# A change to a kernel

A Trainium2 kernel in Tile for eight cores. Each change is traced through the code before it is run; then its result is given, and at the end why.

## The inputs

From the reference program:

~~~python
kernel_name = 'mk_cond_resid_d4_seqx_r8_66fecd'
~~~

The reference program's inputs, by name, type and shape, before any split over the cores:

~~~text
x: bfloat16 [64, 32, 256]
cond_2048: bfloat16 [64, 256]
L0_cond_ada_w: bfloat16 [256, 1536]
L0_cond_ada_b: bfloat16 [1536]
L0_cond_qkv_w: bfloat16 [256, 6144]
L0_cond_qkv_b: bfloat16 [6144]
L0_cond_out_w: bfloat16 [2048, 256]
L0_cond_out_b: bfloat16 [256]
L0_cond_ffn_w1: bfloat16 [256, 1024]
L0_cond_ffn_b1: bfloat16 [1024]
L0_cond_ffn_w2: bfloat16 [1024, 256]
L0_cond_ffn_b2: bfloat16 [256]
L1_cond_W_ih: bfloat16 [256, 768]
L1_cond_W_hh: bfloat16 [256, 768]
L1_cond_b_ih: bfloat16 [768]
L1_cond_b_hh: bfloat16 [768]
L2_cond_rms_weight: bfloat16 [256]
L2_cond_Wk: bfloat16 [256, 256]
L2_cond_Wo: bfloat16 [256, 256]
L2_cond_ln_gamma: bfloat16 [256]
L2_cond_ln_beta: bfloat16 [256]
L3_cond_coupling: bfloat16 [256, 256]
L3_cond_bias: bfloat16 [256]
~~~

## The kernel

This version passes the check below. Parts that the changes do not touch are left out, as marked.

~~~python
import math
import concourse.bass as bass
import concourse.tile as tile
from concourse import mybir
from concourse.masks import make_identity
F32 = mybir.dt.float32
BF16 = mybir.dt.bfloat16
ACT = mybir.ActivationFunctionType
ALU = mybir.AluOpType
AX = mybir.AxisListType
PE, DVE, ACTE, POOL = (mybir.EngineType.PE, mybir.EngineType.DVE, mybir.EngineType.Activation, mybir.EngineType.Pool)
DT = 0.01
A1 = 0.5 * DT
EPS_FHN = 0.08
ALPHA = 0.7
BETA = 0.8
CLAMP = 20.0
SHIFT = ALPHA / BETA
KAPPA = 0.5 * DT * EPS_FHN
A_ADA, A_QKV, A_OWN, A_END = 0, 12, 60, 76
R_OUT, R_F2, R_RMS, R_GAM, R_BET, R_L3B, R_C1, R_END = 0, 2, 4, 6, 8, 10, 12, 14
def input_shard_spec():
    return {"x": (("core_a", "core_b", "hbm"), None, None)}
def kernel(tc, ins, outs):
# ... lines 25 to 27 left out
    with tc.sbuf_pool(name="const", bufs=1) as cp, tc.sbuf_pool(name="work", bufs=2) as wp:
        ident = cp.tile([128, 128], BF16, name="ident")
        make_identity(nc, ident[:])
        rowsA = cp.tile([A_END, 128], BF16, name="rowsA")
        rowsB = cp.tile([R_END, 128], BF16, name="rowsB")
        x_tok = cp.tile([128, 2, 256], BF16, name="x_tok")
# ... lines 34 to 38 left out
        ada_w1 = cp.tile([128, 2, 512], BF16, name="ada_w1")
        nc.sync.dma_start(out=ada_w1[:], in_=asrc[:, :, 0:512])
        qkv_w = [cp.tile([128, 2, 3, 512], BF16, name=f"qkv_w{i}") for i in range(4)]
# ... lines 42 to 45 left out
        ada_w2 = cp.tile([128, 2, 1024], BF16, name="ada_w2")
# ... lines 47 to 51 left out
        b1row = cp.tile([1, 1024], BF16, name="b1row")
        nc.sync.dma_start(out=b1row[:], in_=ins["L0_cond_ffn_b1"][:].unsqueeze(0))
        brz = cp.tile([2, 512], BF16, name="brz")
        bn = cp.tile([1, 2, 256], BF16, name="bn")
# ... lines 56 to 58 left out
        wnat = cp.tile([128, 3, 2, 256], BF16, name="wnat")
        for j, key in enumerate(("L2_cond_Wk", "L2_cond_Wo", "L3_cond_coupling")):
            nc.sync.dma_start(out=wnat[:, j], in_=ins[key][:, :].rearrange("(k p) m -> p k m", p=128))
        out_w = cp.tile([128, 16, 256], BF16, name="out_w")
        nc.sync.dma_start(out=out_w[:], in_=ins["L0_cond_out_w"][:, :].rearrange("(h p) m -> p h m", p=128))
        w1 = cp.tile([128, 2, 1024], BF16, name="w1")
        nc.sync.dma_start(out=w1[:], in_=ins["L0_cond_ffn_w1"][:, :].rearrange("(k p) m -> p k m", p=128))
        w2 = cp.tile([128, 8, 256], BF16, name="w2")
        nc.sync.dma_start(out=w2[:], in_=ins["L0_cond_ffn_w2"][:, :].rearrange("(k p) m -> p k m", p=128))
        wih = cp.tile([128, 2, 768], BF16, name="wih")
        nc.sync.dma_start(out=wih[:], in_=ins["L1_cond_W_ih"][:, :].rearrange("(k p) m -> p k m", p=128))
        whh = cp.tile([128, 2, 768], BF16, name="whh")
        nc.sync.dma_start(out=whh[:], in_=ins["L1_cond_W_hh"][:, :].rearrange("(k p) m -> p k m", p=128))
        ones = cp.tile([128, 128], BF16, name="ones")
        nc.vector.memset(ones[:], 1.0)
        eps6 = cp.tile([128, 1], F32, name="eps6")
        nc.vector.memset(eps6[:], 1e-6)
        junk = cp.tile([128, 4], F32, name="junk")
        VA = cp.tile([128, A_END], F32, name="VA")
        V = cp.tile([128, R_END], F32, name="V")
        ada1 = cp.tile([128, 4, 8], F32, name="ada1")
        ada2 = cp.tile([128, 8, 8], F32, name="ada2")
        x1s = cp.tile([128, 2, 8, 32], F32, name="x1s")
        x1b = cp.tile([128, 2, 256], BF16, name="x1b")
        x2s = cp.tile([128, 2, 8, 32], F32, name="x2s")
        cown = VA[:, A_OWN:A_OWN + 16].rearrange("p (b c) -> p c b", c=2)
        def mm(o, l, r, start, stop):
            nc.tensor.matmul(o, l, r, start=start, stop=stop, skip_group_check=True)
        with tc.psum_pool(name="ps0", bufs=4) as pp, tc.psum_pool(name="ps0b", bufs=1) as pb, tc.sbuf_pool(name="l1", bufs=1) as gp, \
                tc.sbuf_pool(name="lw", bufs=3) as lw, tc.sbuf_pool(name="l0", bufs=1) as lp:
            def bank(dt=F32, n=512):
                return pp.tile([128, n], dt, name="bank", tag="bank")
# ... lines 91 to 93 left out
            xn = lp.tile([128, 2, 256], BF16, name="xn")
            mv = lp.tile([128, 2, 2], F32, name="mv")
            for g in range(2):
                st = wp.tile([128, 6], F32, name="st")
                nc.vector.bn_stats(st[:], x_tok[:, g, :])
                nc.vector.bn_aggr(mv[:, g, :], st[:])
            sd = lp.tile([128, 2], F32, name="sd")
            rstd = lp.tile([128, 2], F32, name="rstd")
# ... lines 102 to 108 left out
            condT = lp.tile([128, 2, 8], BF16, name="condT")
            nc.vector.tensor_copy(condT[:].rearrange("p c b -> p b c"), pv[:, A_OWN:A_OWN + 16].rearrange("p (b c) -> p b c", c=2))
            nc.vector.tensor_copy(VA[:], pv[:, :A_END])
            bvb = lp.tile([128, 16], BF16, name="bvb")
            nc.vector.tensor_copy(bvb[:], pv[:, A_QKV + 32:A_QKV + 48])
            def ada_mm(w, n):
                pa = bank()
                pav = pa[:, :n * 8].rearrange("p (m b) -> p m b", b=8)
                for m in range(n):
                    for k in range(2):
                        mm(pav[:, m, :], w[:, k, m * 128:(m + 1) * 128], condT[:, k, :], k == 0, k == 1)
                return pav
            def bc8(ap, n):
                return ap.unsqueeze(2).broadcast_to([128, n, 8])
            pav = ada_mm(ada_w1, 4)
# ... lines 124 to 129 left out
            x1T = lp.tile([128, 2, 256], BF16, name="x1T")
            b32 = lambda ap: ap.unsqueeze(2).broadcast_to([128, 8, 32])
            t8 = lambda ap: ap.rearrange("p (b t) -> p b t", t=32)
            tmp = [lp.tile([128, 8, 32], F32, name=f"tmp{c}") for c in range(2)]
# ... lines 134 to 139 left out
            attnT = lp.tile([128, 16, 256], BF16, name="attnT")
            xT = lp.tile([128, 2, 256], F32, name="xT")
            sc = 128 ** -0.5
            def project(hg):
                W = qkv_w[hg]
                kT = wp.tile([128, 4, 256], BF16, name="kT")
                qT = wp.tile([128, 4, 256], BF16, name="qT")
                vv = wp.tile([128, 2, 512], BF16, name="vv")
# ... lines 148 to 161 left out
            def project_v(hg, vv):
                for g in range(2):
                    pq = bank()
                    for k in range(2):
                        mm(pq[:], x1T[:, k, g * 128:(g + 1) * 128], qkv_w[hg][:, k, 2, :], k == 0, k == 1)
                    nc.scalar.copy(vv[:, g, :], pq[:])
            def scores(hg, kT, qT):
# ... lines 169 to 175 left out
                mx = wp.tile([128, 8], F32, name="mx")
                nc.vector.tensor_reduce(mx[:], psv, AX.X, ALU.max)
                sh = wp.tile([128, 8, 32], F32, name="sh")
                nc.vector.tensor_tensor(sh[:], psv, mx[:].unsqueeze(2).broadcast_to([128, 8, 32]), ALU.subtract)
                ex = wp.tile([128, 8, 32], F32, name="ex")
                nc.scalar.activation(ex[:], sh[:], ACT.Exp, scale=sc)
                sm = wp.tile([128, 8], F32, name="sm")
                nc.vector.tensor_reduce(sm[:], ex[:], AX.X, ALU.add)
                rs = wp.tile([128, 8], F32, name="rs")
                nc.vector.reciprocal(rs[:], sm[:])
                pr = wp.tile([128, 8, 32], BF16, name="pr")
                nc.vector.tensor_tensor(pr[:], ex[:], rs[:].unsqueeze(2).broadcast_to([128, 8, 32]), ALU.mult)
                pT = wp.tile([128, 256], BF16, name="pT")
                nc.vector.transpose(pT[:], pr[:].rearrange("p n t -> p (n t)"))
                return pT, ex
            def values(hg, vv, pT):
                po = [pb.tile([128, 512], F32, name=f"po{i}", tag=f"po{i}") for i in range(4)]
# ... lines 193 to 204 left out
            def project_out(hg, first, last):
                for g in range(2):
                    for m in range(2):
                        for h in range(4 * hg, 4 * hg + 4):
                            mm(py[:, m * 256 + g * 128:m * 256 + (g + 1) * 128], out_w[:, h, m * 128:(m + 1) * 128], attnT[:, h, g * 128:(g + 1) * 128],
                               first and h == 4 * hg and g == 0 and m == 0, last and h == 15)
            st_ = {}
            for hg in range(4):
# ... lines 213 to 225 left out
                if hg == 3:
# ... lines 227 to 239 left out
                    ob = lp.tile([128, 2], F32, name="ob")
                    nc.vector.tensor_tensor(ob[:], pbv[:, 0:2], V[:, R_OUT:R_OUT + 2], ALU.add)
                    og = lp.tile([128, 2, 8], F32, name="og")
                    nc.vector.tensor_tensor(og[:], ada2[:, 0:2], bc8(ob[:], 2), ALU.mult)
                    og2 = lp.tile([128, 2, 8], F32, name="og2")
                    nc.vector.tensor_tensor(og2[:], ada2[:, 6:8], bc8(V[:, R_F2:R_F2 + 2], 2), ALU.mult)
                    xg = lp.tile([128, 2, 8, 32], F32, name="xg")
                    xg2 = lp.tile([128, 2, 8, 32], F32, name="xg2")
# ... lines 248 to 256 left out
            moff = lp.tile([128, 128], BF16, name="moff")
            nc.gpsimd.memset(moff[:], -1.0 / 256)
            mdiag = lp.tile([128, 128], BF16, name="mdiag")
            nc.gpsimd.tensor_tensor(mdiag[:], ident[:], moff[:], ALU.add)
            def half(ap, g):
                return ap.rearrange("p c (b t) -> p c b t", t=32)[:, :, 4 * g:4 * g + 4]
            def bh(ap, g):
                return ap[:, :, 4 * g:4 * g + 4].unsqueeze(3).broadcast_to([128, 2, 4, 32])
            def flat(t_):
                return t_[:].rearrange("p c b t -> p c (b t)")
            pr_ = pb.tile([128, 32, 2, 8], F32, name="pr_", tag="po0")
            pz_ = pb.tile([128, 32, 2, 8], F32, name="pz_", tag="po1")
            ph_ = [pb.tile([128, 16, 2, 8, 2], F32, name=f"ph{i}", tag=f"po{2 + i}") for i in range(2)]
# ... lines 270 to 280 left out
            wb = pp.tile([128, 512], F32, name="wb", tag="bank")
            def keep_warm(n, src):
                for _ in range(n):
                    mm(wb[:, :256], ones[:], src, True, True)
            keep_warm(6, attnT[:, 15, :])
            hh = [{}, {}]
            for g in range(2):
                d = hh[g]
                t1 = lp.tile([128, 2, 4, 32], F32, name=f"t1_{g}")
                nc.vector.tensor_tensor(t1[:], half(py[:].rearrange("p (c n) -> p c n", c=2), g), bh(ada2[:, 0:2], g), ALU.mult)
                xrb = lp.tile([128, 2, 4, 32], BF16, name=f"xrb{g}")
                nc.vector.tensor_tensor(xrb[:], t1[:], xg[:, :, 4 * g:4 * g + 4], ALU.add)
                xx = lp.tile([128, 2, 4, 32], F32, name=f"xx{g}")
                nc.gpsimd.tensor_tensor(xx[:], t1[:], xg2[:, :, 4 * g:4 * g + 4], ALU.add)
                d.update(t1=t1, xrb=xrb, xx=xx)
            for g in range(2):
# ... lines 297 to 304 left out
                sq = lp.tile([128, 2, 128], BF16, name=f"sq{g}")
                nc.scalar.activation(sq[:], pcv, ACT.Square)
                d.update(pc=pc, sq=sq)
            for g in range(2):
# ... lines 309 to 313 left out
                xs = lp.tile([128, 2, 4, 32], F32, name=f"xs{g}")
                nc.vector.tensor_tensor(xs[:], pc[:, :256].rearrange("p (c b t) -> p c b t", c=2, b=4), bh(ada2[:, 4:6], g), ALU.mult)
                sd2 = lp.tile([128, 1], F32, name=f"sd2{g}")
                nc.scalar.activation(sd2[:], pc[:, 256:257], ACT.Sqrt, bias=eps6[:], scale=1.0 / 256)
                rs2 = lp.tile([128, 1], F32, name=f"rs2{g}")
                nc.vector.reciprocal(rs2[:], sd2[:])
                dg = lp.tile([128, 128], BF16, name=f"dg{g}")
# ... lines 321 to 323 left out
                t2 = lp.tile([128, 2, 4, 32], F32, name=f"t2_{g}")
                nc.vector.tensor_tensor(flat(t2), flat(xs), pc[:, 384:512].unsqueeze(1).broadcast_to([128, 2, 128]), ALU.mult)
                x2T = lp.tile([128, 2, 4, 32], BF16, name=f"x2T{g}")
                nc.vector.tensor_tensor(x2T[:], t2[:], bh(ada2[:, 2:4], g), ALU.add)
                d.update(x2T=x2T)
            for g in range(2):
                d = hh[g]
                gl = lp.tile([128, 8, 128], BF16, name=f"gl{g}")
# ... lines 332 to 341 left out
            for g in range(2):
# ... lines 343 to 347 left out
                t3 = lp.tile([128, 2, 4, 32], F32, name=f"t3_{g}")
# ... lines 349 to 351 left out
            ps_ = [pp.tile([128, 512], F32, name=f"ps{i}", tag="bank") for i in range(2)]
# ... lines 353 to 362 left out
            def scaled(name, src, v, shape):
                t_ = cp.tile(shape, BF16, name=name)
                nc.gpsimd.tensor_scalar(t_[:], src, v, None, ALU.mult)
                return t_
            def quad(name, c1, c3):
                q = cp.tile([128, 16, 4], F32, name=name)
                nc.vector.memset(q[:], 0.0)
                nc.vector.memset(q[:, :, 1], c1)
                nc.vector.memset(q[:, :, 3], c3)
                return q
# ... lines 373 to 379 left out
            WMAX = A1 * (CLAMP ** 3 / 3.0 - CLAMP)
            KB = KAPPA * BETA
            wkT = cp.tile([128, 2, 256], BF16, name="wkT")
            wom = cp.tile([128, 2, 256], BF16, name="wom")
            wC = cp.tile([128, 2, 256], BF16, name="wC")
            wC2 = cp.tile([128, 2, 256], BF16, name="wC2")
            wC3 = cp.tile([128, 2, 256], BF16, name="wC3")
            wC6 = cp.tile([128, 2, 256], BF16, name="wC6")
            mrow = cp.tile([128, 2, 256], BF16, name="mrow")
            for k in range(2):
                nc.gpsimd.tensor_copy(mrow[:, k, k * 128:(k + 1) * 128], mdiag[:])
                nc.gpsimd.tensor_copy(mrow[:, k, (1 - k) * 128:(2 - k) * 128], moff[:])
            qkbc = cp.tile([128, 2, 128], BF16, name="qkbc")
            x2b = cp.tile([128, 2, 8, 32], BF16, name="x2b")
            blk = cp.tile([128, 2, 8, 8], F32, name="blk")
            blkb = cp.tile([128, 2, 8, 8], BF16, name="blkb")
            xb = cp.tile([128, 2, 8, 32], F32, name="xb")
            xe = cp.tile([128, 2, 8, 32], F32, name="xe")
            x3s = cp.tile([128, 2, 8, 32], F32, name="x3s")
            E = cp.tile([128, 2, 8, 32], F32, name="E")
            AE6 = cp.tile([128, 32, 16], F32, name="AE6")
            AE3b = cp.tile([128, 32, 16], BF16, name="AE3b")
            bsh = gp.tile([128, 2], F32, name="bsh")
            c16 = lambda ap: ap.rearrange("p (c b) -> p c b", c=2)
            rz = gp.tile([128, 32], F32, name="rz")
            nz = gp.tile([128, 32], F32, name="nz")
            nc.vector.memset(rz[:], 0.0)
            nc.vector.memset(nz[:], 0.0)
            hb = lw.tile([128, 32], BF16, name="hb")
            hf = lw.tile([128, 32], F32, name="hf")
            nc.vector.tensor_copy(hb[:, 1::2].rearrange("p (c b) -> p c b", c=2), cown)
            nc.vector.tensor_copy(hf[:, 1::2].rearrange("p (c b) -> p c b", c=2), cown)
            def new(name, dt=F32, bufs=None):
                return lw.tile([128, 16], dt, name=name, bufs=bufs) if bufs else lw.tile([128, 16], dt, name=name)
            def d3(ap):
                return ap.unsqueeze(2).broadcast_to([128, ap.shape[1], 3])
            def inj(i, w, src, start=False, which="ts"):
                if "t" in which:
                    mm(tb[i], w[:], src, start, True)
                if "s" in which:
                    mm(sb[i][:, :, 1:4], w[:], d3(src), start, True)
            def couple(i, w, T, which, ms=(0, 1)):
                for m in ms:
                    for k in range(2):
                        l = w[:, k, m * 128:(m + 1) * 128]
                        r = T[:, k * 8:k * 8 + 8]
                        if which == "t":
                            mm(tb[i][:, m * 8:m * 8 + 8], l, r, False, True)
                        else:
                            mm(sb[i][:, m * 8:m * 8 + 8, 1:4], l, d3(r), False, True)
            def tanh(src):
                T = new("T", BF16, 6)
                nc.scalar.activation(T[:], src, ACT.Tanh, scale=third)
                return T
            def scan(src, q):
                w = lw.tile([128, 16, 4], BF16, name="w", bufs=6)
                nc.vector.tensor_tensor_scan(w[:].rearrange("p n w -> p (n w)"), q[:].rearrange("p n w -> p (n w)"), src.rearrange("p n w -> p (n w)"), 0.0, ALU.add, ALU.mult)
                return w
            def clip(name, src, lo, hi, dt=F32):
                o = new(name, dt)
                nc.vector.tensor_scalar(o[:], src, lo, hi, ALU.max, ALU.min)
                return o
            def stt(name, in0, s, in1, dt=F32):
                o = new(name, dt)
                nc.vector.scalar_tensor_tensor(o[:], in0, s, in1, ALU.mult, ALU.add)
                return o
            def ptt(name, a, b, op, dt=F32):
                o = new(name, dt)
                nc.gpsimd.tensor_tensor(o[:], a, b, op)
                return o
            def amul(name, src, v, dt=F32):
                o = new(name, dt)
                nc.scalar.mul(o[:], src, v)
                return o
            man = tc.manual_schedule(engines={PE, DVE, ACTE})
            man.__enter__()
            xc = None
            def centre(th, first):
                for m in range(2):
                    o = xc[m][:, :256].rearrange("p (b t) -> p b t", t=32)[:, :, th * 16:th * 16 + 16]
                    for k in range(2):
                        mm(o, mrow[:, k, m * 128:(m + 1) * 128], x2b[:, k, :, th * 16:th * 16 + 16], first and k == 0, False)
            N = 2
            P_LO, P_HI = 3 * A1 * (-CLAMP - SHIFT), 3 * A1 * (CLAMP - SHIFT)
            tb, sb = [None] * 3, [None] * 3
            def plain(i, pool, tag):
                b_ = pool.tile([128, 512], F32, name=f"TB{i}", tag=tag)
                tb[i] = b_[:, :16]
            def quads(i, pool, tag):
                b_ = pool.tile([128, 512], F32, name=f"SB{i}", tag=tag)
                nc.vector.memset(b_[:, :64], 0.0)
                sb[i] = b_[:, :64].rearrange("p (n w) -> p n w", w=4)
                return b_
            KQ = 2 * KAPPA * A1 / 3.0
            C3 = 1 - KB * (1 - KB)
            def pmuls():
                return [amul(f"pm{i}", P3[:], f) for i, f in enumerate(
                    (2 * C3, 2 * C3 + 2 * third * (2 - KB - (2 + KB) * C3), -(1 - KB), third * (1 - 2 * KB) + 2 * third * C3 * C3))]
            def stage(i, w, T, srcs, order):
                for o in order.split():
                    if o[0] == "c":
                        couple(i, w, T, o[1], (int(o[2]),) if len(o) > 2 else (0, 1))
                    else:
                        m_, src = srcs[o[0]]
                        inj(i, m_, src, which=o[1])
            acc = None
            for t in range(32):
# ... lines 487 to 498 left out
                zz = lw.tile([128, 16, 2], F32, name="zz")
                zt = lw.tile([128, 16], F32, name="zt")
                pzt = pz_[:, t].rearrange("p c b -> p (c b)")
                nc.scalar.activation(zt[:], pzt, ACT.Sigmoid)
                nc.scalar.activation(zz[:, :, 0], pzt, ACT.Sigmoid, scale=-1.0)
                so = ps_[t % 2][:, :32]
                nc.vector.tensor_tensor_scan(so, rz[:], ph_[th][:, tl].rearrange("p c b w -> p (c b w)"), 0.0, ALU.mult, ALU.add)
                nc.vector.tensor_tensor(zz[:, :, 1], zt[:], hf[:, 1::2], ALU.mult)
                nc.scalar.activation(nz[:, 1::2], so[:, 1::2], ACT.Tanh)
                hb = lw.tile([128, 32], BF16, name="hb")
                hf = lw.tile([128, 32], F32, name="hf")
                zzf = zz[:].rearrange("p n w -> p (n w)")
                nc.vector.tensor_tensor_scan(hb[:], nz[:], zzf, 0.0, ALU.mult, ALU.add)
                nc.vector.tensor_tensor_scan(hf[:], nz[:], zzf, 0.0, ALU.mult, ALU.add)
                hv = hf[:, 1::2].rearrange("p (c b) -> p c b", c=2)
                n = t // 4
                nc.gpsimd.tensor_tensor(x2s[:, :, :, t], x1s[:, :, :, t], hv, ALU.add)
                nc.gpsimd.tensor_tensor(x2b[:, :, :, t], x1s[:, :, :, t], hv, ALU.add)
                if t % 4 == 1:
                    acc = lw.tile([128, 2, 8], F32, name="acc")
                    nc.gpsimd.tensor_tensor(acc[:], x2s[:, :, :, t - 1], x2s[:, :, :, t], ALU.add)
                elif t % 4 == 2:
                    acc2 = lw.tile([128, 2, 8], F32, name="acc2")
                    nc.gpsimd.tensor_tensor(acc2[:], acc[:], x2s[:, :, :, t], ALU.add)
                    if t == 30:
                        acc3 = lw.tile([128, 2, 8], F32, name="acc3")
                        nc.gpsimd.tensor_tensor(acc3[:], acc2[:], x1s[:, :, :, 31], ALU.add)
                elif t % 4 == 3 and t < 31:
                    nc.gpsimd.tensor_tensor(blk[:, :, n], acc2[:], x2s[:, :, :, t], ALU.add)
                    nc.gpsimd.tensor_tensor(blkb[:, :, n], acc2[:], x2s[:, :, :, t], ALU.add)
                if t == 1:
                    qr = gp.tile([128, 2], BF16, name="qr")
                    nc.vector.tensor_tensor(qr[:], V[:, R_C1:R_C1 + 2], V[:, R_RMS:R_RMS + 2], ALU.mult)
                    nc.vector.tensor_scalar(bsh[:], V[:, R_L3B:R_L3B + 2], -SHIFT, None, ALU.add)
                    nc.vector.tensor_tensor(bsh[:], bsh[:], V[:, R_BET:R_BET + 2], ALU.add)
                if t == 2:
                    pqk = pp.tile([128, 512], F32, name="pqk", tag="bank")
                    for hc in range(2):
                        for k in range(2):
                            mm(pqk[:, hc:hc + 1], wnat[:, 0, k, hc * 128:(hc + 1) * 128], qr[:, k:k + 1], hc + k == 0, k == 1)
                    nc.vector.tensor_copy(qkbc[:], pqk[:, 0:2].unsqueeze(2).broadcast_to([128, 2, 128]))
                if 3 <= t < 7 or t == 8 or t == 10:
                    i, c = ((0, 0), (0, 1), (1, 0), (1, 1), None, (2, 0), None, (2, 1))[t - 3]
                    if i == 1:
                        pw = pp.tile([128, 512], F32, name="pw", tag="bank")
                        for k in range(2):
                            mm(pw[:, :256], wnat[:, 1, k, c * 128:(c + 1) * 128], mrow[:, k, :], k == 0, k == 1)
                    else:
                        pw = pp.tile([128, 1024], BF16, name="pw", tag="bank")
# ... lines 548 to 560 left out
                if t == 18:
                    xc = [pp.tile([128, 512], F32, name=f"xc{m}", tag="bank") for m in range(2)]
# ... lines 563 to 591 left out
            pk = pb.tile([128, 512], F32, name="pk", tag="po0")
            psc = pb.tile([128, 512], F32, name="psc", tag="po1")
# ... lines 594 to 598 left out
            k2 = gp.tile([128, 2, 64], BF16, name="k2")
            nc.scalar.activation(k2[:].rearrange("p m n -> p (m n)"), pk[:, :128], ACT.Square)
            pms = pb.tile([128, 512], F32, name="pms", tag="po0")
            for m in range(2):
                mm(pms[:, :64], ones[:], k2[:, m, :], m == 0, m == 1)
            rms = gp.tile([128, 64], F32, name="rms")
            nc.scalar.activation(rms[:], pms[:, :64], ACT.Sqrt, bias=eps6[:], scale=1.0 / 256)
            nc.scalar.activation(junk[:, 1:2], rms[:, 0:1], ACT.Exp, scale=0.0)
            centre(1, False)
            rr = gp.tile([128, 64], F32, name="rr")
            nc.vector.reciprocal(rr[:], rms[:])
            scs = gp.tile([128, 8, 8], F32, name="scs")
            nc.vector.tensor_tensor(scs[:].rearrange("p n b -> p (n b)"), psc[:, :64], rr[:], ALU.mult)
            mx = gp.tile([128, 8], F32, name="mx2")
            nc.vector.tensor_reduce(mx[:], scs[:].rearrange("p n b -> p b n"), AX.X, ALU.max)
            sh = gp.tile([128, 8, 8], F32, name="sh2")
            nc.vector.tensor_tensor(sh[:], scs[:], mx[:].unsqueeze(1).broadcast_to([128, 8, 8]), ALU.subtract)
            ex = gp.tile([128, 8, 8], F32, name="ex2")
            nc.scalar.activation(ex[:], sh[:], ACT.Exp)
            for m in range(2):
                nc.gpsimd.tensor_scalar(xe[:, m], x2s[:, m], bsh[:, m:m + 1], None, ALU.add)
            for m in range(2):
                nc.gpsimd.tensor_scalar(xb[:, m], x2s[:, m], V[:, R_BET + m:R_BET + m + 1], None, ALU.add)
            def send(t0, n, engs):
                h = (n + 15) // 16
                k = n // h
                mine = lw.tile([128, h, 256], BF16, name=f"mine{t0}", bufs=1)
                every = lw.tile([128, 8, h, 256], BF16, name=f"every{t0}", bufs=1)
                for i in range(h):
                    for c in range(2):
                        nc.tensor.transpose(pt[:k * 8, (i * 2 + c) * 128:(i * 2 + c + 1) * 128],
                                            OT[t0 + i * k][:, c].rearrange("p b t -> p (b t)"), ident[:])
                nc.vector.tensor_copy(mine[:k * 8].rearrange("p h d -> p (h d)"), pt[:k * 8, :h * 256])
                with tc.collective(replica_groups=[list(range(8))], shared_outs=[every[:k * 8]], sems=1) as cc:
                    (recv,) = cc.sems
                    cc.remote_dma_broadcast_einops(every[:k * 8], mine[:k * 8], remote_sem=recv, repeat="R p h f -> S p R h f")
                    cc.wait_inc(recv, 16, acquire=[every[:k * 8]])
                ov = out[:, :, :].rearrange("(r b) t d -> b t r d", r=8)
                for i in range(h):
                    for b in range(8):
                        engs[b % len(engs)].dma_start(out=ov[b, t0 + i * k:t0 + (i + 1) * k], in_=every[b * k:(b + 1) * k, :, i, :])
            OT = {t0: gp.tile([128, 2, 8, k], BF16, name=f"OT{t0}") for t0, k in ((0, 12), (12, 12), (24, 8))}
            def ot(t):
                t0 = t // 12 * 12
                return OT[t0][:, :, :, t - t0]
            TAIL = 24
            nc.scalar.activation(junk[:, 2:3], ex[:, 0, 0:1], ACT.Sqrt, scale=0.0)
            plain(0, pp, "bank")
            quads(0, pb, "po0")
            plain(2, pp, "bank")
            inj(0, ident, qh[:], start=True)
            couple(0, wC3, T1, "t")
            couple(0, wC3, T1, "s")
            inj(0, nident, p1b[:])
            inj(0, n3ident, w1c[:])
            wbk = gp.tile([128, 2, 8, 8], F32, name="wbk")
            nc.vector.tensor_tensor(wbk[:], blk[:], ex[:].unsqueeze(1).broadcast_to([128, 2, 8, 8]), ALU.mult)
            sm = gp.tile([128, 8], F32, name="sm2")
            nc.vector.tensor_reduce(sm[:], ex[:].rearrange("p n b -> p b n"), AX.X, ALU.add)
            at = gp.tile([128, 2, 8], F32, name="at")
            nc.vector.tensor_reduce(at[:], wbk[:].rearrange("p c n b -> p c b n"), AX.X, ALU.add)
            rs = gp.tile([128, 8], F32, name="rs2")
            nc.vector.reciprocal(rs[:], sm[:])
            atb = gp.tile([128, 2, 8], BF16, name="atb")
            nc.vector.tensor_tensor(atb[:], at[:], rs[:].unsqueeze(1).broadcast_to([128, 2, 8]), ALU.mult)
            for m in range(2):
                o = xc[m][:, :256].rearrange("p (b t) -> p b t", t=32)
                for k in range(2):
                    mm(o, wom[:, k, m * 128:(m + 1) * 128], atb[:, k, :].unsqueeze(2).broadcast_to([128, 8, 32]), False, k == 1)
            sq = gp.tile([128, 2, 256], BF16, name="sq2")
            yg = gp.tile([128, 2, 256], F32, name="yg")
            plain(1, pb, "po1")
            sb1 = quads(1, pb, "po3")
            for m in range(2):
                nc.scalar.activation(sq[:, m], xc[m][:, :256], ACT.Square)
                nc.vector.tensor_scalar(yg[:, m], xc[m][:, :256], V[:, R_GAM + m:R_GAM + m + 1], None, ALU.mult)
            for m in range(2):
                for g in range(2):
                    mm(sb1[:, 128 + g:129 + g], sq[:, m, g * 128:(g + 1) * 128], ones[:, 0:1], m + g == 0, m == 1)
            sd = gp.tile([128, 2], F32, name="sd3")
            nc.scalar.activation(sd[:], sb1[:, 128:130], ACT.Sqrt, bias=eps6[:], scale=1.0 / 256)
            nc.scalar.activation(junk[:, 3:4], sd[:, 0:1], ACT.Tanh, scale=0.0)
            rsd = gp.tile([128, 2], F32, name="rsd")
            nc.vector.reciprocal(rsd[:], sd[:])
            dg = gp.tile([128, 2, 128], BF16, name="dg3")
            pd = pp.tile([128, 512], F32, name="pd", tag="bank")
            for g in range(2):
                nc.vector.tensor_scalar(dg[:, g], ident[:], rsd[:, g:g + 1], None, ALU.mult)
                mm(pd[:, g * 128:(g + 1) * 128], ones[:], dg[:, g], g == 0, True)
            yn = gp.tile([128, 2, 8, 32], F32, name="yn")
            pdv = pd[:, :256].rearrange("p (b t) -> p b t", t=32)
            ygv = yg[:].rearrange("p c (b t) -> p c b t", t=32)
            ev = E[:].rearrange("p c b t -> p t c b")
            def ae(dst, f, t0, t1, eng):
                o = dst[:, t0:t1].rearrange("p t (c b) -> p t c b", c=2)
                if eng is nc.scalar:
                    nc.scalar.mul(o, ev[:, t0:t1], f * A1)
                else:
                    eng.tensor_scalar(o, ev[:, t0:t1], f * A1, None, ALU.mult)
            def drive(t0, t1, eng):
                n = t1 - t0
                nc.vector.tensor_tensor(yn[:, :, :, t0:t1], ygv[:, :, :, t0:t1], pdv[:, :, t0:t1].unsqueeze(1).broadcast_to([128, 2, 8, n]), ALU.mult)
                eng.tensor_tensor(E[:, :, :, t0:t1], yn[:, :, :, t0:t1], xe[:, :, :, t0:t1], ALU.add)
            def outx(t0, t1):
                nc.gpsimd.tensor_tensor(x3s[:, :, :, t0:t1], yn[:, :, :, t0:t1], xb[:, :, :, t0:t1], ALU.add)
            def spread(t):
                if t == 1:
                    ae(AE3b, 3.0, 4, 16, nc.scalar)
                    outx(0, 16)
                if t == 2:
                    ae(AE6, 6.0, 4, 16, nc.scalar)
                if t == 4:
                    ae(AE3b, 3.0, 16, 32, nc.scalar)
                if t == 5:
                    ae(AE6, 6.0, 16, 32, nc.scalar)
                    outx(16, 32)
            drive(0, 4, nc.vector)
            ae(AE3b, 3.0, 0, 4, nc.vector)
            ae(AE6, 6.0, 0, 4, nc.vector)
            inj(0, ident, AE3b[:, 0])
            pt = pp.tile([128, 1024], BF16, name="pt", tag="bank")
            inj(1, ident, AE3b[:, 0], start=True)
            for t in range(32):
                last = t == 31
                if t > 0:
# ... lines 724 to 728 left out
                    Qc = clip("Qc", sb[N][:, :, 1], -3 * CLAMP, 3 * CLAMP)
                    stage(0, wC3, T1, {"q": (ident, qh[:]), "w": (n3ident, w1c[:])}, "ct qt cs wt qs ws")
                T1h = amul("T1h", T1[:], 0.5)
                A6 = ptt("A6", AE6[:, t], pm[0][:], ALU.subtract)
                B6 = ptt("B6", AE6[:, t], pm[1][:], ALU.subtract)
                u6h = ptt("u6h", Qc[:], AE6[:, t], ALU.add, BF16)
                V3 = stt("V3", Qc[:], 1 - 1.5 * KQ, pm[2][:], BF16)
                spread(t)
                inj(N, nident, w1c[:], start=True)
                inj(1, ident, V3[:])
                T2 = tanh(tb[0])
                T12 = ptt("T12", T1h[:], T2[:], ALU.add)
# ... lines 741 to 744 left out
                Z = stt("Z", Qc[:], KQ * (0.5 - KB * C3), pm[3][:])
                V4 = stt("V4", sb[0][:, :, 1], -3 * KQ, G4[:], BF16)
                v2 = stt("v2", w2[:, :, 1], C3 * 54 * KAPPA, Z[:])
                stage(1, wC3, T2, {"w": (n3ident, w2[:, :, 3])}, "ct cs0 wt cs1 ws")
                inj(N, ident, u6h[:])
                inj(N, nident2, w2[:, :, 3])
                inj(0, ident, V4[:], start=True)
                if t == 0:
                    drive(4, 16, nc.gpsimd)
                if t == 2:
                    drive(16, 32, nc.gpsimd)
                T3 = tanh(tb[1])
                T123 = ptt("T123", T12[:], T3[:], ALU.add, BF16)
                if t > 0:
                    qf = amul("qf", Qc[:], third)
                    nc.gpsimd.tensor_tensor(ot(t - 1), c16(qf[:]), x3s[:, :, :, t - 1], ALU.add)
                w3 = scan(sb[1], qd2)
                cs = stt("cs", w2[:, :, 1], -54 * KAPPA * (1 - KB), m2[:])
                v3 = stt("v3", sb[1][:, :, 1], KQ * (1 - KB), v2[:])
                S = stt("S", sb[1][:, :, 1], -KQ, cs[:], BF16)
# ... lines 765 to 767 left out
                inj(N, nident, w3[:, :, 3])
                inj(N, ident, S[:])
                if t == TAIL:
                    send(0, TAIL, [nc.sync])
                T4 = tanh(tb[0])
                w4 = scan(sb[0], qd1)
                if not last:
                    pn = stt("pn", sb[0][:, :, 1], 0.5 * KQ, v3[:])
                    P3 = clip("P3", pn[:], P_LO, P_HI)
                    p1b = clip("p1b", pn[:], P_LO, P_HI, BF16)
                stage(N, wC, T4, {"w": (nident, w4[:, :, 3])}, "cs ct0 ws ct1 wt")
                if not last:
                    inj(0, ident, AE3b[:, t + 1], start=True)
                    inj(1, ident, AE3b[:, t + 1], start=True)
                    inj(0, nident, p1b[:])
            Qc = clip("Qc", sb[N][:, :, 1], -3 * CLAMP, 3 * CLAMP)
            nc.vector.scalar_tensor_tensor(ot(31), c16(Qc[:]), third, x3s[:, :, :, 31], ALU.mult, ALU.add)
            send(TAIL, 32 - TAIL, [nc.sync, nc.scalar])
            man.__exit__(None, None, None)
~~~

## The check

Each version is built for the chip and then run in the instruction-level simulator with its race detector on. The run must end, and the outputs must be finite and agree with the reference within bounds. A version can fail by a data race, a semaphore race, a deadlock, NaN or inf, wrong values, a read of memory that it has not written, or a refusal by the build. The simulator fills memory that was never written with NaN and refuses most reads of bytes that still belong to an earlier tile. Tile gives a tile its slot at its first write; tiles of one tag take their slots in the order in which the code first writes them, while other ready work may be reordered; a deadlock over slots is found when the kernel is built.

## Change 1, to the kernel above

~~~diff
--- before.py
+++ after.py
@@ -71,6 +71,8 @@
         nc.sync.dma_start(out=whh[:], in_=ins["L1_cond_W_hh"][:, :].rearrange("(k p) m -> p k m", p=128))
         ones = cp.tile([128, 128], BF16, name="ones")
         nc.vector.memset(ones[:], 1.0)
+        mean = cp.tile([128, 128], BF16, name="mean")
+        nc.vector.memset(mean[:], 1.0 / 256)
         eps6 = cp.tile([128, 1], F32, name="eps6")
         nc.vector.memset(eps6[:], 1e-6)
         junk = cp.tile([128, 4], F32, name="junk")
@@ -393,13 +395,14 @@
             x2b = cp.tile([128, 2, 8, 32], BF16, name="x2b")
             blk = cp.tile([128, 2, 8, 8], F32, name="blk")
             blkb = cp.tile([128, 2, 8, 8], BF16, name="blkb")
-            xb = cp.tile([128, 2, 8, 32], F32, name="xb")
-            xe = cp.tile([128, 2, 8, 32], F32, name="xe")
             x3s = cp.tile([128, 2, 8, 32], F32, name="x3s")
             E = cp.tile([128, 2, 8, 32], F32, name="E")
             AE6 = cp.tile([128, 32, 16], F32, name="AE6")
             AE3b = cp.tile([128, 32, 16], BF16, name="AE3b")
             bsh = gp.tile([128, 2], F32, name="bsh")
+            csh = gp.tile([128, 2], F32, name="csh")
+            gam3 = gp.tile([128, 2], F32, name="gam3")
+            nc.vector.tensor_scalar(gam3[:], V[:, R_GAM:R_GAM + 2], 3 * A1, None, ALU.mult)
             c16 = lambda ap: ap.rearrange("p (c b) -> p c b", c=2)
             rz = gp.tile([128, 32], F32, name="rz")
             nz = gp.tile([128, 32], F32, name="nz")
@@ -451,9 +454,10 @@
                 o = new(name, dt)
                 nc.scalar.mul(o[:], src, v)
                 return o
-            man = tc.manual_schedule(engines={PE, DVE, ACTE})
+            man = tc.manual_schedule(engines={PE, DVE, ACTE, POOL})
             man.__enter__()
             xc = None
+            NA = 6
             def centre(th, first):
                 for m in range(2):
                     o = xc[m][:, :256].rearrange("p (b t) -> p b t", t=32)[:, :, th * 16:th * 16 + 16]
@@ -462,8 +466,11 @@
             N = 2
             P_LO, P_HI = 3 * A1 * (-CLAMP - SHIFT), 3 * A1 * (CLAMP - SHIFT)
             tb, sb = [None] * 3, [None] * 3
+            tb1 = []
             def plain(i, pool, tag):
                 b_ = pool.tile([128, 512], F32, name=f"TB{i}", tag=tag)
+                if i == 1:
+                    tb1.append(b_)
                 tb[i] = b_[:, :16]
             def quads(i, pool, tag):
                 b_ = pool.tile([128, 512], F32, name=f"SB{i}", tag=tag)
@@ -508,7 +515,8 @@
                 hb = lw.tile([128, 32], BF16, name="hb")
                 hf = lw.tile([128, 32], F32, name="hf")
                 zzf = zz[:].rearrange("p n w -> p (n w)")
-                nc.vector.tensor_tensor_scan(hb[:], nz[:], zzf, 0.0, ALU.mult, ALU.add)
+                if t < 31:
+                    nc.vector.tensor_tensor_scan(hb[:], nz[:], zzf, 0.0, ALU.mult, ALU.add)
                 nc.vector.tensor_tensor_scan(hf[:], nz[:], zzf, 0.0, ALU.mult, ALU.add)
                 hv = hf[:, 1::2].rearrange("p (c b) -> p c b", c=2)
                 n = t // 4
@@ -531,6 +539,7 @@
                     nc.vector.tensor_tensor(qr[:], V[:, R_C1:R_C1 + 2], V[:, R_RMS:R_RMS + 2], ALU.mult)
                     nc.vector.tensor_scalar(bsh[:], V[:, R_L3B:R_L3B + 2], -SHIFT, None, ALU.add)
                     nc.vector.tensor_tensor(bsh[:], bsh[:], V[:, R_BET:R_BET + 2], ALU.add)
+                    nc.vector.tensor_scalar(csh[:], V[:, R_L3B:R_L3B + 2], -1.0, SHIFT, ALU.mult, ALU.add)
                 if t == 2:
                     pqk = pp.tile([128, 512], F32, name="pqk", tag="bank")
                     for hc in range(2):
@@ -600,9 +609,9 @@
             nc.scalar.activation(k2[:].rearrange("p m n -> p (m n)"), pk[:, :128], ACT.Square)
             pms = pb.tile([128, 512], F32, name="pms", tag="po0")
             for m in range(2):
-                mm(pms[:, :64], ones[:], k2[:, m, :], m == 0, m == 1)
+                mm(pms[:, :64], mean[:], k2[:, m, :], m == 0, m == 1)
             rms = gp.tile([128, 64], F32, name="rms")
-            nc.scalar.activation(rms[:], pms[:, :64], ACT.Sqrt, bias=eps6[:], scale=1.0 / 256)
+            nc.scalar.activation(rms[:], pms[:, :64], ACT.Sqrt, bias=eps6[:], scale=1.0)
             nc.scalar.activation(junk[:, 1:2], rms[:, 0:1], ACT.Exp, scale=0.0)
             centre(1, False)
             rr = gp.tile([128, 64], F32, name="rr")
@@ -615,34 +624,40 @@
             nc.vector.tensor_tensor(sh[:], scs[:], mx[:].unsqueeze(1).broadcast_to([128, 8, 8]), ALU.subtract)
             ex = gp.tile([128, 8, 8], F32, name="ex2")
             nc.scalar.activation(ex[:], sh[:], ACT.Exp)
+            x3e = gp.tile([128, 2, 8, 32], F32, name="x3e")
             for m in range(2):
-                nc.gpsimd.tensor_scalar(xe[:, m], x2s[:, m], bsh[:, m:m + 1], None, ALU.add)
-            for m in range(2):
-                nc.gpsimd.tensor_scalar(xb[:, m], x2s[:, m], V[:, R_BET + m:R_BET + m + 1], None, ALU.add)
-            def send(t0, n, engs):
-                h = (n + 15) // 16
-                k = n // h
-                mine = lw.tile([128, h, 256], BF16, name=f"mine{t0}", bufs=1)
-                every = lw.tile([128, 8, h, 256], BF16, name=f"every{t0}", bufs=1)
-                for i in range(h):
-                    for c in range(2):
-                        nc.tensor.transpose(pt[:k * 8, (i * 2 + c) * 128:(i * 2 + c + 1) * 128],
-                                            OT[t0 + i * k][:, c].rearrange("p b t -> p (b t)"), ident[:])
-                nc.vector.tensor_copy(mine[:k * 8].rearrange("p h d -> p (h d)"), pt[:k * 8, :h * 256])
-                with tc.collective(replica_groups=[list(range(8))], shared_outs=[every[:k * 8]], sems=1) as cc:
+                nc.gpsimd.tensor_scalar(x3e[:, m], x2s[:, m], bsh[:, m:m + 1], 3 * A1, ALU.add, ALU.mult)
+            x60 = gp.tile([128, 2, 8], F32, name="x60")
+            nc.gpsimd.tensor_scalar(x60[:], x3e[:, :, :, 0], 2.0, None, ALU.mult)
+            PIECES = {0: 11, 11: 11, 22: 10}
+            OT = {t0: gp.tile([128, 2, 8, k], BF16, name=f"OT{t0}") for t0, k in PIECES.items()}
+            mine = {t0: gp.tile([8 * k, 256], BF16, name=f"mine{t0}") for t0, k in PIECES.items()}
+            pts = {}
+            def move(t0, c, pe, eng=None):
+                if (t0, c) not in pts:
+                    b_ = pp.tile([128, 1024], BF16, name=f"pt{t0}{c}", tag="bank")
+                    pts[t0, c] = b_[:8 * PIECES[t0], :128]
+                o = pts[t0, c]
+                if pe:
+                    nc.tensor.transpose(o, OT[t0][:, c].rearrange("p b t -> p (b t)"), ident[:])
+                elif eng is nc.scalar:
+                    eng.copy(mine[t0][:, c * 128:(c + 1) * 128], o)
+                else:
+                    nc.vector.tensor_copy(mine[t0][:, c * 128:(c + 1) * 128], o)
+            def send(t0):
+                k = PIECES[t0]
+                every = gp.tile([64, k, 256], BF16, name=f"every{t0}")
+                src = mine[t0][:].rearrange_multi_partition("(b t) f -> b t f", b=8)
+                with tc.collective(replica_groups=[list(range(8))], shared_outs=[every[:]], sems=1) as cc:
                     (recv,) = cc.sems
-                    cc.remote_dma_broadcast_einops(every[:k * 8], mine[:k * 8], remote_sem=recv, repeat="R p h f -> S p R h f")
-                    cc.wait_inc(recv, 16, acquire=[every[:k * 8]])
-                ov = out[:, :, :].rearrange("(r b) t d -> b t r d", r=8)
-                for i in range(h):
-                    for b in range(8):
-                        engs[b % len(engs)].dma_start(out=ov[b, t0 + i * k:t0 + (i + 1) * k], in_=every[b * k:(b + 1) * k, :, i, :])
-            OT = {t0: gp.tile([128, 2, 8, k], BF16, name=f"OT{t0}") for t0, k in ((0, 12), (12, 12), (24, 8))}
+                    cc.remote_dma_broadcast_einops(every[:], src, remote_sem=recv, repeat="R b t f -> S (R b) t f")
+                    cc.wait_inc(recv, 16, acquire=[every[:]])
+                nc.sync.dma_start(out=out[:, t0:t0 + k, :], in_=every[:])
             def ot(t):
-                t0 = t // 12 * 12
+                t0 = t // 11 * 11
                 return OT[t0][:, :, :, t - t0]
-            TAIL = 24
             nc.scalar.activation(junk[:, 2:3], ex[:, 0, 0:1], ACT.Sqrt, scale=0.0)
+            moves = {12: (0, 0), 13: (0, 1), 23: (11, 0), 24: (11, 1)}
             plain(0, pp, "bank")
             quads(0, pb, "po0")
             plain(2, pp, "bank")
@@ -661,62 +676,71 @@
             nc.vector.reciprocal(rs[:], sm[:])
             atb = gp.tile([128, 2, 8], BF16, name="atb")
             nc.vector.tensor_tensor(atb[:], at[:], rs[:].unsqueeze(1).broadcast_to([128, 2, 8]), ALU.mult)
+            plain(1, pb, "po1")
+            sb1 = quads(1, pb, "po3")
+            vb = sb1[:, 128:130]
+            pd = tb1[0][:, 128:384]
+            sq = gp.tile([128, 2, 32, 8], BF16, name="sq2")
+            yg = gp.tile([128, 2, 8, 32], F32, name="yg")
             for m in range(2):
                 o = xc[m][:, :256].rearrange("p (b t) -> p b t", t=32)
                 for k in range(2):
                     mm(o, wom[:, k, m * 128:(m + 1) * 128], atb[:, k, :].unsqueeze(2).broadcast_to([128, 8, 32]), False, k == 1)
-            sq = gp.tile([128, 2, 256], BF16, name="sq2")
-            yg = gp.tile([128, 2, 256], F32, name="yg")
-            plain(1, pb, "po1")
-            sb1 = quads(1, pb, "po3")
-            for m in range(2):
-                nc.scalar.activation(sq[:, m], xc[m][:, :256], ACT.Square)
-                nc.vector.tensor_scalar(yg[:, m], xc[m][:, :256], V[:, R_GAM + m:R_GAM + m + 1], None, ALU.mult)
+                nc.scalar.activation(sq[:, m].rearrange("p t b -> p b t"), o, ACT.Square)
+                nc.vector.tensor_scalar(yg[:, m], o, gam3[:, m:m + 1], None, ALU.mult)
             for m in range(2):
                 for g in range(2):
-                    mm(sb1[:, 128 + g:129 + g], sq[:, m, g * 128:(g + 1) * 128], ones[:, 0:1], m + g == 0, m == 1)
+                    mm(vb[:, g:g + 1], sq[:, m, g * 16:g * 16 + 16].rearrange("p t b -> p (t b)"), ones[:, 0:1], m + g == 0, m == 1)
             sd = gp.tile([128, 2], F32, name="sd3")
-            nc.scalar.activation(sd[:], sb1[:, 128:130], ACT.Sqrt, bias=eps6[:], scale=1.0 / 256)
+            nc.scalar.activation(sd[:], vb, ACT.Sqrt, bias=eps6[:], scale=1.0 / 256)
             nc.scalar.activation(junk[:, 3:4], sd[:, 0:1], ACT.Tanh, scale=0.0)
             rsd = gp.tile([128, 2], F32, name="rsd")
             nc.vector.reciprocal(rsd[:], sd[:])
-            dg = gp.tile([128, 2, 128], BF16, name="dg3")
-            pd = pp.tile([128, 512], F32, name="pd", tag="bank")
-            for g in range(2):
-                nc.vector.tensor_scalar(dg[:, g], ident[:], rsd[:, g:g + 1], None, ALU.mult)
-                mm(pd[:, g * 128:(g + 1) * 128], ones[:], dg[:, g], g == 0, True)
+            dg = [gp.tile([128, 128], BF16, name=f"dg3{g}") for g in range(2)]
+            nc.vector.tensor_scalar(dg[0][:], ident[:], rsd[:, 0:1], None, ALU.mult)
+            nc.gpsimd.tensor_scalar(dg[1][:], ident[:], rsd[:, 1:2], None, ALU.mult)
+            mm(pd[:, 0:128], ones[:], dg[0][:], True, True)
+            pdt = pd.rearrange("p (t b) -> p b t", b=8)
+            pds = gp.tile([128, 256], F32, name="pds")
+            pdst = pds[:].rearrange("p (t b) -> p b t", b=8)
+            pt_ = lambda ap: ap.rearrange("p c b t -> p t c b")
+            tcb = lambda ap: ap.rearrange("p t (c b) -> p t c b", c=2)
+            two = lambda ap, n: ap.unsqueeze(1).broadcast_to([128, 2, 8, n])
             yn = gp.tile([128, 2, 8, 32], F32, name="yn")
-            pdv = pd[:, :256].rearrange("p (b t) -> p b t", t=32)
-            ygv = yg[:].rearrange("p c (b t) -> p c b t", t=32)
-            ev = E[:].rearrange("p c b t -> p t c b")
-            def ae(dst, f, t0, t1, eng):
-                o = dst[:, t0:t1].rearrange("p t (c b) -> p t c b", c=2)
-                if eng is nc.scalar:
-                    nc.scalar.mul(o, ev[:, t0:t1], f * A1)
-                else:
-                    eng.tensor_scalar(o, ev[:, t0:t1], f * A1, None, ALU.mult)
-            def drive(t0, t1, eng):
-                n = t1 - t0
-                nc.vector.tensor_tensor(yn[:, :, :, t0:t1], ygv[:, :, :, t0:t1], pdv[:, :, t0:t1].unsqueeze(1).broadcast_to([128, 2, 8, n]), ALU.mult)
-                eng.tensor_tensor(E[:, :, :, t0:t1], yn[:, :, :, t0:t1], xe[:, :, :, t0:t1], ALU.add)
-            def outx(t0, t1):
-                nc.gpsimd.tensor_tensor(x3s[:, :, :, t0:t1], yn[:, :, :, t0:t1], xb[:, :, :, t0:t1], ALU.add)
-            def spread(t):
-                if t == 1:
-                    ae(AE3b, 3.0, 4, 16, nc.scalar)
-                    outx(0, 16)
-                if t == 2:
-                    ae(AE6, 6.0, 4, 16, nc.scalar)
-                if t == 4:
-                    ae(AE3b, 3.0, 16, 32, nc.scalar)
-                if t == 5:
-                    ae(AE6, 6.0, 16, 32, nc.scalar)
-                    outx(16, 32)
-            drive(0, 4, nc.vector)
-            ae(AE3b, 3.0, 0, 4, nc.vector)
-            ae(AE6, 6.0, 0, 4, nc.vector)
+            yn0 = gp.tile([128, 2, 8], F32, name="yn0")
+            nc.vector.tensor_tensor(yn0[:], yg[:, :, :, 0], pd[:, 0:8].unsqueeze(1).broadcast_to([128, 2, 8]), ALU.mult)
+            nc.vector.tensor_tensor(c16(AE3b[:, 0]), yn0[:], x3e[:, :, :, 0], ALU.add)
+            nc.vector.scalar_tensor_tensor(c16(AE6[:, 0]), yn0[:], 2.0, x60[:], ALU.mult, ALU.add)
             inj(0, ident, AE3b[:, 0])
-            pt = pp.tile([128, 1024], BF16, name="pt", tag="bank")
+            CUT = [0, NA, 13, 20, 26, 32]
+            PLAN = {0: (None, (0, "pool"), ((0, "act"), (0, "act4"), (0, "act4"), (1, "act2"))),
+                    1: ((1, "pool"), (2, "pool"), ((3, "act"), (3, "act4"), (4, "act"), (4, "act4"))),
+                    2: ((3, "pool"), (4, "pool"), ((5, "act"), (5, "act4"), (6, "act"), (6, "act4"))),
+                    3: ((5, "pool"), (6, "pool"), ((7, "act"), (7, "act4"), (8, "act"), (8, "act4"))),
+                    4: ((7, "pool"), (8, "pool"), ((9, "act"), (9, "act4"), (10, "act"), (10, "act4")))}
+            def spread(t, at):
+                if (t, at) == (0, "dve"):
+                    nc.vector.tensor_tensor(yn[:, :, :, 0:NA], yg[:, :, :, 0:NA], two(pdt[:, :, 0:NA], NA), ALU.mult)
+                if (t, at) == (0, "pe"):
+                    mm(pd[:, 128:256], ones[:], dg[1][:], True, True)
+                if (t, at) == (1, "act"):
+                    nc.scalar.copy(pds[:, NA * 8:], pd[:, NA * 8:])
+                for i, (a, b_, four) in PLAN.items():
+                    w = slice(CUT[i], CUT[i + 1])
+                    n = CUT[i + 1] - CUT[i]
+                    if a == (t, at):
+                        nc.gpsimd.tensor_tensor(yn[:, :, :, w], yg[:, :, :, w], two(pdst[:, :, w], n), ALU.mult)
+                    if b_ == (t, at):
+                        nc.gpsimd.tensor_tensor(E[:, :, :, w], yn[:, :, :, w], x3e[:, :, :, w], ALU.add)
+                    for j, f in enumerate(four):
+                        if f != (t, at):
+                            continue
+                        if j == 0:
+                            nc.scalar.copy(tcb(AE3b[:, w]), pt_(E[:, :, :, w]))
+                        elif j == 1:
+                            nc.scalar.mul(tcb(AE6[:, w]), pt_(E[:, :, :, w]), 2.0)
+                        else:
+                            nc.scalar.activation(x3s[:, j - 2, :, w], E[:, j - 2, :, w], ACT.Identity, bias=csh[:, j - 2:j - 1], scale=1.0 / (3 * A1))
             inj(1, ident, AE3b[:, 0], start=True)
             for t in range(32):
                 last = t == 31
@@ -731,12 +755,17 @@
                 T1h = amul("T1h", T1[:], 0.5)
                 A6 = ptt("A6", AE6[:, t], pm[0][:], ALU.subtract)
                 B6 = ptt("B6", AE6[:, t], pm[1][:], ALU.subtract)
+                spread(t, "dve")
                 u6h = ptt("u6h", Qc[:], AE6[:, t], ALU.add, BF16)
+                if t - 1 in moves:
+                    move(*moves[t - 1], False)
                 V3 = stt("V3", Qc[:], 1 - 1.5 * KQ, pm[2][:], BF16)
-                spread(t)
                 inj(N, nident, w1c[:], start=True)
+                if t in moves:
+                    move(*moves[t], True)
                 inj(1, ident, V3[:])
                 T2 = tanh(tb[0])
+                spread(t, "act2")
                 T12 = ptt("T12", T1h[:], T2[:], ALU.add)
                 w2 = scan(sb[0], qd1)
                 G4 = stt("G4", Qc[:], 1 + 3 * KB * KQ, A6[:])
@@ -749,11 +778,9 @@
                 inj(N, ident, u6h[:])
                 inj(N, nident2, w2[:, :, 3])
                 inj(0, ident, V4[:], start=True)
-                if t == 0:
-                    drive(4, 16, nc.gpsimd)
-                if t == 2:
-                    drive(16, 32, nc.gpsimd)
+                spread(t, "pe")
                 T3 = tanh(tb[1])
+                spread(t, "act")
                 T123 = ptt("T123", T12[:], T3[:], ALU.add, BF16)
                 if t > 0:
                     qf = amul("qf", Qc[:], third)
@@ -767,9 +794,11 @@
                 couple(N, wC2, T123, "s")
                 inj(N, nident, w3[:, :, 3])
                 inj(N, ident, S[:])
-                if t == TAIL:
-                    send(0, TAIL, [nc.sync])
+                if t in (15, 26):
+                    send(0 if t == 15 else 11)
+                spread(t, "pool")
                 T4 = tanh(tb[0])
+                spread(t, "act4")
                 w4 = scan(sb[0], qd1)
                 if not last:
                     pn = stt("pn", sb[0][:, :, 1], 0.5 * KQ, v3[:])
@@ -782,5 +811,9 @@
                     inj(0, nident, p1b[:])
             Qc = clip("Qc", sb[N][:, :, 1], -3 * CLAMP, 3 * CLAMP)
             nc.vector.scalar_tensor_tensor(ot(31), c16(Qc[:]), third, x3s[:, :, :, 31], ALU.mult, ALU.add)
-            send(TAIL, 32 - TAIL, [nc.sync, nc.scalar])
+            for c in range(2):
+                move(22, c, True)
+            for c in range(2):
+                move(22, c, False, (nc.vector, nc.scalar)[c])
+            send(22)
             man.__exit__(None, None, None)
~~~

### Trace

1. Hunks in order.
- `mean`: bf16 [128,128] of 1/256 in `cp`.
- `xb`, `xe` removed; `csh`, `gam3` added.
- Pool joins the manual schedule; `NA = 6`; `plain` keeps the TB1 tile in `tb1`.
- The `hb` scan is skipped at t=31; `csh` is written at t=1.
- `pms` uses `mean`, and its Sqrt has scale 1.
- `x3e`, `x60`; pieces of 11, 11 and 10 steps; `move`, `send`, `mine`, `pts` (tag "bank"), `every` [64,k,256].
- `sq` becomes token-major; `pd` lies in TB1's bank at columns 128:384; `dg` becomes two tiles; `yn0` is new.
- `spread` is driven by `PLAN`, `CUT` and a position name.
- The loop gains spread calls "dve", "act2", "pe", "act", "pool", "act4", plus moves and sends. The tail moves and sends piece 22.

2. Mean. `mean` is 2^-8, exact in bf16. The sum now carries the factor that `scale=1.0 / 256` carried, and `eps6` is still added after it. The value is the same.

3. `hb` at t=31. Its skipped scan was its only printed write. Within the printed code no t=32 consumes it, and the scan into `hf` remains, feeding `x2s` and `x2b`. The recurrence matmuls are in left-out lines 487 to 498 and run only for t up to 31.

4. Scaling. `x3e` = 3·A1·(x2 + L3B − SHIFT + BET), and `yg` carries `gam3` = 3·A1·gamma. So E is 3·A1 times the drive. AE3b is a copy of E and AE6 is twice it. x3s = E/(3·A1) + `csh`, with `csh` = SHIFT − L3B, which gives yn + x2 + BET as before. The algebra holds.

5. Does `pd` in TB1's bank destroy a partial sum? `mm(pd[:, 0:128], ..., True, True)` precedes `inj(1, ident, AE3b[:, 0], start=True)`, so no group is open in `tb[1]`. The second, `mm(pd[:, 128:256], ...)`, is issued at (0,"pe"), after `stage(1, ...)` has added its last term. The Trainium skill's PSUM page says a first-matmul flag clears bits over the bank and leaves data, so `T3 = tanh(tb[1])` still reads the sum. The next printed write of `tb[1]` has start=True. Lines 765 to 767 are left out. Across engines, tile dependencies keep accesses to the bank apart. `vb` lies in SB1's bank: its m+g==0 matmul clears bits, g=1 then overwrites, and the later `inj(1, ..., start=True)` restarts the quads.

6. Token order. `vb[:, g]` on partition tl·8+b is token (t=16g+tl, b). `dg` is diagonal in that index, so `pd` column t·8+b holds rsd of (t,b), matching `"p (t b) -> p b t"`. (0,"dve") reads t 0..5, columns 0..47, all inside the first matmul's 128. `pds` is written from column 48 at (1,"act"), and Pool reads it from t=6 on. Pool therefore never names PSUM.

7. PSUM slots, tag "bank", bufs=4: xc0, xc1 and TB0 are live until `yg`, and TB2 is first written in the loop. Then `pt00` and `pt01` are first written at t=12 and 13, and released by the copies at t=13 and 14. `pt110` and `pt111` come at t=23 and 24, and `pt220` and `pt221` at the end. At most two are live beside TB0 and TB2, so slots taken from the free pool suffice.

8. Pieces. At t=12 `move(0,0,True)` needs ot(10), written at t=11. At t=23 piece 11 needs ot(21), written at t=22. `mine[0]` has both halves after t=14, and `send` is at t=15. `mine[11]` is complete at t=25, and its send is at t=26. Each transpose gives 88 or 80 partitions by 128 columns, matching the slices. `send` views `mine` through `rearrange_multi_partition`. The DMA page warns that an SBUF pattern stepping whole partitions in a later dim is mis-addressed; whether this helper splits the transfer is not visible, so it stays open.

9. `PLAN` by hand, with CUT = [0, 6, 13, 20, 26, 32]. Calls in one trip come in this order: "dve", "act2", "pe", "act" (after T3), "pool" (after the sends), "act4" (after T4).
- i=1: yn at (1,"pool"), after `pds` at (1,"act"); E at (2,"pool"); AE3b at (3,"act"); x3s at (4). AE3b[:,6] is first needed by the end of t=5. Good.
- i=2: yn (3,"pool"), E (4,"pool"), AE3b (5,"act"), needed by the end of t=12. Good.
- i=4: yn (7), E (8), AE3b (9), x3s (10), far ahead of t=26. Good.
- i=0: a is None, and yn[0:6] comes from (0,"dve"). b is (0,"pool"), and four[0] is (0,"act").

10. Is E[0:6] written before (0,"act")? At that call, with j=0, the code issues `nc.scalar.copy(tcb(AE3b[:, w]), pt_(E[:, :, :, w]))` with w=0:6. The only writer of `E` is `nc.gpsimd.tensor_tensor(E[:, :, :, w], ...)` under `b_ == (t, at)`. For i=0 that fires at (0,"pool"), later in the same trip. Before it, no other entry has a Pool step at t=0. The removed `drive(0, 4, nc.vector)` used to fill E before the loop; its replacement fills only `AE3b[:, 0]` and `AE6[:, 0]` through `yn0`. `E` is a fresh `cp` tile with no earlier write.

11. Can a dependency rescue it? Dependencies follow traced order. When the copy is traced there is no writer to depend on, so the later Pool write becomes a write after that read and waits for the copy. ACT and Pool are both in the manual schedule, so each also keeps its own traced order. The copy reads unwritten bytes on every schedule, and it would place them in AE3b[:,0:6], which feeds `inj(0, ident, AE3b[:, t + 1], start=True)` at the end of t=0. AE6 at (0,"act4") and x3s at (0,"act4") and (1,"act2") come after the Pool write, so only the AE3b copy is misplaced.

12. Weighing. Steps 2 to 7 close, and step 8 leaves only the source view open. Step 10 is certain and is met in the first trip, before any send. The forecast is a read of never-written memory: the ACT copy of E[:, :, :, 0:6] at (0,"act"). NaN in AE3b would be the downstream form if that read were let through.

Verdict before the run: it reads memory that it has not written, or goes out of bounds (chance of passing: 4 in 100).

### Result

The version read memory that it had not written, or went out of bounds.

~~~text
concourse.bass_interp.WorkerFailure: Worker process crashed during simulation: 1 (exit code 1), 2 (exit code 1), 3 (exit code 1), 4 (exit code 1), 5 (exit code 1), 6 (exit code 1), 7 (exit code 1), 8 (exit code 1)
Worker 1 raised RuntimeError: Attempt to read data for sbuf tensor E_1164 (id: 138) accessed memory that's uninitialized
(The other workers' errors are in this exception's `raised`, and on stderr.)
~~~

## Trying a fix

Steps 10 and 11 found this fault: worker 1's `E_1164` is the tile `E`, read uninitialized by the `(0, "act")` copy, and all eight workers run that line. Group 0's sum needs a place after `(0, "dve")` and before `(0, "act")`; `(0, "pe")` is one.

~~~diff
--- before.py
+++ after.py
@@ -714,5 +714,5 @@
             inj(0, ident, AE3b[:, 0])
             CUT = [0, NA, 13, 20, 26, 32]
-            PLAN = {0: (None, (0, "pool"), ((0, "act"), (0, "act4"), (0, "act4"), (1, "act2"))),
+            PLAN = {0: (None, (0, "pe"), ((0, "act"), (0, "act4"), (0, "act4"), (1, "act2"))),
                     1: ((1, "pool"), (2, "pool"), ((3, "act"), (3, "act4"), (4, "act"), (4, "act4"))),
                     2: ((3, "pool"), (4, "pool"), ((5, "act"), (5, "act4"), (6, "act"), (6, "act4"))),
~~~

At `(0, "pe")` Pool adds `yn`, written at `(0, "dve")`, to `x3e`, so `E[:, :, :, 0:6]` precedes the copy into `AE3b`. Groups 1 to 4 already keep that order. No tile or slot is added, and the Pool order follows the trace, so no cycle arises. What remains is a fault that the early stop hid: the partition-splitting view in `send`, or the shared bank of `pd` and `tb[1]`. A pass is likely. Chance of passing: 86 in 100.

The patched version passed the check.

The passing run confirms that the patch cures the fault in the simulator; no chip ran it. It puts the sum before `T123` in Pool's traced order and gives up no part of the change. The try's "needs a place after `(0, "dve")`" is too narrow: within that call the multiply into `yn` already precedes the `PLAN` loop. Moving the copy to `(0, "act4")`, still before the `inj` of column 1, would also do.

## Why change 1 failed

The rule comes from the check's terms and the code: a tile's bytes must be written, in traced order, before a copy like this one reads them, since the dependencies that Tile draws itself make a reader here wait only for writers traced before it. Before the change `drive(0, 4, nc.vector)` stood ahead of the loop and protected the first columns.

A chip would be harmed: the copy would put leftover SBUF bytes in `AE3b[:, 0:6]`, and columns 1 to 5 would be injected into the sums (not run).

The trace in hindsight. The forecast was right. Step 10 decided it, and step 11 showed that no dependency could reorder the pair. Recounted: `CUT` gives 0:6 for entry 0; column 6 is first injected at the end of t=5 and column 13 at the end of t=12; `pd` columns 0 to 47 lie inside the first 128; the pieces are 88, 88 and 80 partitions. Step 9 skipped entry 3, whose order is the same as that of its neighbours. Step 3 rested partly on left-out lines 487 to 498, and step 5 on 765 to 767. Step 8 left the `rearrange_multi_partition` source open; the patched version keeps that view and passed, which settles the doubt for the check only. What steps 5 and 7 describe is also unchanged in the patched version.

To carry over. When a table of (trip, position) pairs replaces straight-line calls that fill a tile, write out the order of the positions within one trip and check each entry's producer against its first reader, above all the first entry, whose producer and reader share trip 0.
